# A change to a kernel

A Trainium2 kernel in raw Bass. Each change is traced through the code before it is run; then its result is given, and at the end why.

## The inputs

From the reference program:

~~~python
kernel_name = 'mk_seq_postln_d2_jaxref_r8_4bdee6'
~~~

The reference program's inputs, by name, type and shape:

~~~text
L0_attn_x: float32 [8, 256, 256]
L0_attn_Wq: float32 [16, 128, 256]
L0_attn_Wk: float32 [16, 128, 256]
L0_attn_Wv: float32 [16, 128, 256]
L0_ffn_router_w: float32 [256, 16]
L0_ffn_router_b: float32 [16]
L0_ffn_expert_w: float32 [256, 256]
L0_ffn_expert_b: float32 [256]
L1_attn_W: float32 [512, 256]
L1_attn_b: float32 [512]
L1_ffn_rms_weight: float32 [256]
L1_ffn_router_w: float32 [256, 8]
L1_ffn_w_gate: float32 [8, 256, 128]
L1_ffn_w_up: float32 [8, 256, 128]
L1_ffn_w_down: float32 [8, 128, 256]
L1_ffn_sw_gate: float32 [256, 128]
L1_ffn_sw_up: float32 [256, 128]
L1_ffn_sw_down: float32 [128, 256]
~~~

## The kernel

This version passes the check below. Parts that the changes do not touch are left out, as marked.

~~~python
from contextlib import ExitStack
import concourse.bass as bass
from concourse import mybir
F32 = mybir.dt.float32
BF16 = mybir.dt.bfloat16
I32 = mybir.dt.int32
ACT = mybir.ActivationFunctionType
ALU = mybir.AluOpType
AX = mybir.AxisListType
P = 128
NB, T, C = 8, 256, 256
TT = T // P
NT = NB * TT
HC = 128
# ... lines 15 to 20 left out
NEG = -1.0e30
SCALE = float(HD) ** -0.5
LN_EPS = 1e-5
E0 = 16
TOP = NB * T // E0
BITS = 30
E1, TOP1 = 8, 2
FF = 128
RMS_EPS = 1e-6
# ... lines 30 to 35 stand in the diff
    with ExitStack() as whole:
        def keep(name, shape, dt=F32):
            return whole.enter_context(nc.sbuf_tensor(name, shape, dt))
        m = Kept()
        m.x = keep("x", [P, NT, C])
        m.xT = keep("xT", [P, 2, NB * T])
        m.sg = keep("sg", [P, NT, E0])
        m.ident = keep("ident", [P, P])
        m.half_neg = keep("half_neg", [P, NT])
        m.same = keep("same", [P, NB, E0])
# ... lines 46 to 52 stand in the diff
        m.r1w = keep("r1w", [P, 2, E1])
        m.wg = keep("wg", [P, E1 + 1, 2, FF])
        m.wu = keep("wu", [P, E1 + 1, 2, FF])
        m.wd = keep("wd", [FF, E1 + 1, C])
        attention(nc, m, x_in, Wq, Wk, Wv, r0_w, r0_b, e0_w, e0_b, W1, b1, rms_w, r1_w, w_gate, w_up, w_down,
                  sw_gate, sw_up, sw_down)
        rest_of_layers(nc, m, out)
class Kept:
    pass
def attention(nc, m, x_in, Wq, Wk, Wv, r0_w, r0_b, e0_w, e0_b, W1, b1, rms_w, r1_w, w_gate, w_up, w_down,
              sw_gate, sw_up, sw_down):
    with ExitStack() as ctx:
        x, xT, sg, ident, half_neg = m.x, m.xT, m.sg, m.ident, m.half_neg
        def sb(name, shape, dt=F32):
            return ctx.enter_context(nc.sbuf_tensor(name, shape, dt))
        def psum(name, shape, dt=F32):
            return ctx.enter_context(nc.psum_tensor(name, shape, dt))
        def sem(name):
            return ctx.enter_context(nc.semaphore(name))
        def at_least(eng, s, n):
            if n > 0:
                eng.wait_ge(s, n)
# ... lines 75 to 93 left out
        bst = sb("bst", [P, TT, 6])
        mv = sb("mv", [P, TT, 2])
        rstd = sb("rstd", [P, TT])
        shift = sb("shift", [P, TT])
# ... lines 98 to 105 left out
        ld_w = sem("ld_w")
        ld_x = [sem(f"ld_x{b}") for b in range(NB)]
        consts = sem("consts")
        wT_ps, wT_sb = sem("wT_ps"), sem("wT_sb")
        inT_ps, inT_sb = sem("inT_ps"), sem("inT_sb")
        qkv_ps, part_a, part_r, part_b, parts = sem("qkv_ps"), sem("part_a"), sem("part_r"), sem("part_b"), sem("parts")
        fill_ps, k_sb, q_sb = sem("fill_ps"), sem("k_sb"), sem("q_sb")
        a_ps, a_max = sem("a_ps"), sem("a_max")
        nm_tok, nmT_ps, nmT_sb, nm_rows = sem("nm_tok"), sem("nmT_ps"), sem("nmT_sb"), sem("nm_rows")
        b_ps, b_exp, b_cut, pv_ps, o_sb = sem("b_ps"), sem("b_exp"), sem("b_cut"), sem("pv_ps"), sem("o_sb")
        ot_ps = sem("ot_ps")
        ln_mv, ln_rs, ln_x = sem("ln_mv"), sem("ln_rs"), sem("ln_x")
        xT_ps, xT_sb = sem("xT_ps"), sem("xT_sb")
        lg_ps, lg_in, lg_sub, lg_exp, s_tok = sem("lg_ps"), sem("lg_in"), sem("lg_sub"), sem("lg_exp"), sem("s_tok")
        o_div, added, filled = sem("o_div"), sem("added"), sem("filled")
        dve_c, act_c, pool_c = sem("dve_c"), sem("act_c"), sem("pool_c")
        ld_later, masks = sem("ld_later"), sem("masks")
# ... lines 123 to 137 left out
        block = ctx.enter_context(nc.Block())
        @block.sync
        def _(sp):
            sp.dma_start(x[:, 0:TT, :], x_in[0].rearrange("(n p) c -> p n c", p=P)).then_inc(ld_x[0], 16)
            for i, w in enumerate((Wq, Wk, Wv)):
                sp.dma_start(w_nat[:, i, :], w[:, 0:HD, 0:HC]).then_inc(ld_w, 16)
            sp.dma_start(r0w[:, :, :], r0_w.rearrange("(k p) e -> p k e", p=P)).then_inc(ld_w, 16)
            sp.dma_start(rb0[:, :], r0_b.partition_broadcast(P)).then_inc(ld_w, 16)
# ... lines 146 to 152 stand in the diff
                     (m.r1w[:, :, :], r1_w.rearrange("(k p) e -> p k e", p=P)),
                     (m.wg[:, 0, :, :], sw_gate.rearrange("(k p) f -> p k f", p=P)),
                     (m.wu[:, 0, :, :], sw_up.rearrange("(k p) f -> p k f", p=P)), (m.wd[:, 0, :], sw_down),
                     (m.wg[:, 1:, :, :], w_gate.rearrange("e (k p) f -> p e k f", p=P)),
                     (m.wu[:, 1:, :, :], w_up.rearrange("e (k p) f -> p e k f", p=P)),
                     (m.wd[:, 1:, :], w_down.rearrange("e f c -> f e c"))]
            for dst, src in later:
                sp.dma_start(dst, src, allow_slow_non_contiguous=True).then_inc(ld_later, 16)
            for b in range(NB):
                sp.wait_ge(nmT_sb, b + 1)
# ... lines 163 to 166 left out
            sp.wait_ge(ld_later, 16 * len(later))
        N_LDW = 16 * (3 + 2)
        @block.gpsimd
        def _(pool):
            pool.memset(ident[:, :], 0.0).then_inc(pool_c, 1)
            pool.memset(ident_b[:, :], 0.0).then_inc(pool_c, 1)
            pool.memset(causal[:, :, :], 0.0).then_inc(pool_c, 1)
            pool.memset(half_neg[:, :], -0.5).then_inc(pool_c, 1)
            pool.wait_ge(pool_c, 4)
# ... lines 176 to 180 left out
            pool.memset(m.ones[:, :], 1.0).then_inc(pool_c, 1)
# ... lines 182 to 187 left out
            pool.tensor_copy(m.same[:, 1:, :], m.same[:, 0:1, :].to_broadcast([P, NB - 1, E0])).then_inc(masks, 1)
# ... lines 189 to 191 left out
            def cut(b, u, lo, hi):
                pool.wait_ge(b_exp, 12 * b + 6 * u + hi)
                w = P if lo == 0 else T
                part = probs[:, u, lo:hi, :].rearrange("p c (h t) -> p (c h) t", t=w)[:, :, 0:P]
                pool.affine_select(out=part, in_=part, compare_op=ALU.is_ge, fill=0.0, base=0,
                                   pattern=[[0, 8], [1, P]], channel_multiplier=-1).then_inc(b_cut, 1)
            def add_attn(b):
                for t in range(TT):
                    pool.wait_ge(o_div, TT * b + t + 1)
                    xv = x[:, TT * b + t, 0:HC].rearrange("p (r a d) -> p a r d", a=2, d=HD)
                    pool.tensor_tensor(xv, xv, attn[:, t, :, :, :], ALU.add).then_inc(added, 1)
            def normalise(b):
                pool.wait_ge(ln_mv, b + 1)
                pool.tensor_tensor(rstd[:, :], mv[:, :, 1], half_neg[:, 0:TT], ALU.pow).then_inc(ln_rs, 1)
                pool.wait_ge(ln_rs, 2 * b + 1)
                pool.tensor_tensor(shift[:, :], mv[:, :, 0], rstd[:, :], ALU.mult).then_inc(ln_rs, 1)
                pool.wait_ge(ln_rs, 2 * b + 2)
                for t in range(TT):
                    xv = x[:, TT * b + t, :]
                    pool.tensor_scalar(xv, xv, rstd[:, t:t + 1], shift[:, t:t + 1], ALU.mult, ALU.subtract
                                       ).then_inc(ln_x, 1)
# ... lines 213 to 226 left out
        def _(act):
# ... lines 228 to 236 left out
            def qkv_out(b, t):
                act.wait_ge(qkv_ps, TT * b + t + 1)
                bank = misc[(QKV0 + t) % 2]
# ... lines 240 to 243 left out
                act.copy(vaug[:, b % 3, t, :, 0:HD],
                         bank[:, 2 * P:3 * P].rearrange("p (h d) -> p h d", d=HD)).then_inc(act_c, 1)
# ... lines 246 to 270 left out
            def lg_out(b):
                act.wait_ge(lg_sub, b + 1)
                act.activation(sg[:, TT * b:TT * (b + 1), :], lg[:, :, :], ACT.Exp).then_inc(lg_exp, 1)
# ... lines 274 to 303 left out
        def _(dve):
            ticks = [0]
            def tick(ins):
                ticks[0] += 1
                ins.then_inc(dve_c, 1)
                return ticks[0]
# ... lines 310 to 387 left out
            def statistics(b):
                for t in range(TT):
                    dve.wait_ge(added, TT * b + t + 1)
                    v = tick(dve.bn_stats(bst[:, t, :], x[:, TT * b + t, :]))
                at_least(dve, ln_x, TT * b)
                for t in range(TT):
                    dve.wait_ge(dve_c, v)
                    v = tick(dve.bn_aggr(mv[:, t, :], bst[:, t, :]))
                dve.wait_ge(dve_c, v)
                dve.tensor_scalar(mv[:, :, 1], mv[:, :, 1], LN_EPS, None, ALU.add).then_inc(ln_mv, 1)
# ... lines 398 to 440 left out
        def _(pe):
            pe.wait_ge(consts, N_CONST)
            pe.wait_ge(ld_w, N_LDW)
            for i in range(3):
                mm = pe.transpose(misc[0][:, i * P:(i + 1) * P], w_nat[:, i, :], ident[:, :])
            mm.then_inc(wT_ps, 1)
            pe.wait_ge(wT_sb, 1)
            def scores_a(b, k):
                n = 12 * b + k
                u, c, par, pairs = chunk(k)
                bank = abank[n % 2]
# ... lines 452 to 459 left out
                for j, pair in enumerate(pairs):
                    mm = pe.matmul(bank[:, j * w:(j + 1) * w], qT[:, b % 2, par, pair, t * P:(t + 1) * P],
                                   kT[:, b % 2, pair, 0:w], start=False, stop=True, skip_group_check=True)
                mm.then_inc(a_ps, 1)
            def scores_b(b, k):
                n = 12 * b + k
                u, c, par, pairs = chunk(k)
                bank = bbank[n % 3]
# ... lines 468 to 471 left out
                for j, pair in enumerate(pairs):
                    mm = pe.matmul(bank[:, j * w:(j + 1) * w], kT[:, b % 2, pair, s0:s0 + P],
                                   qT[:, b % 2, par, pair, t0:T], start=True, stop=True)
                mm.then_inc(b_ps, 1)
            def values(b, u):
                pe.wait_ge(b_cut, 4 * b + 2 * u + 2)
                at_least(pe, o_sb, 2 * b + u)
                for par in range(2):
# ... lines 480 to 484 left out
                    for j in range(4):
                        h = 8 * u + 2 * j + par
                        mm = pe.matmul(obank[32 * j:32 * j + 32, par * T + P:(par + 1) * T], vaug[:, b % 3, 1, h, :],
# ... lines 488 to 495 left out
            def nm_rows_T(b):
                free_bank(b + 1, NMT)
                pe.wait_ge(nm_tok, b + 1)
                for t in range(TT):
                    mm = pe.transpose(misc[NMT % 2][:, :].bitcast(BF16)[0:48, t * P:(t + 1) * P],
                                      nm[:, t, :, :, :].rearrange("p a i r -> p (a i r)"), ident_b[:, :])
                mm.then_inc(nmT_ps, 1)
            def o_T(b, t):
# ... lines 504 to 506 left out
                for par in range(2):
                    for u in range(2):
                        g = par * 2 + u
                        mm = pe.transpose(misc[(OT0 + t) % 2][:, g * P:(g + 1) * P],
                                          oT[:, b % 2, u, par, t * P:(t + 1) * P], ident[:, :])
                mm.then_inc(ot_ps, 1)
            def in_tr(b):
                free_bank(b - 1, INT)
                pe.wait_ge(ld_x[b], 16)
                for t in range(TT):
                    mm = pe.transpose(misc[INT % 2][:, t * P:(t + 1) * P], x[:, TT * b + t, 0:HC], ident[:, :])
# ... lines 518 to 523 left out
            def fill(b, f):
# ... lines 525 to 527 left out
                for a in range(2):
                    for r in range(2):
                        for t in range(TT):
                            pair = 2 * f + r
                            mm = pe.transpose(view[:, a, r, t, :],
                                              stack[:, a, t, 2 * pair:2 * pair + 2, :].rearrange("p h d -> p (h d)"),
                                              ident_b[:, :])
                mm.then_inc(fill_ps, 1)
            def x_T(b):
                free_bank(b + 2, XT)
                pe.wait_ge(ln_x, TT * (b + 1))
                for k in range(2):
                    for t in range(TT):
                        mm = pe.transpose(misc[XT % 2][:, (k * TT + t) * P:(k * TT + t + 1) * P],
                                          x[:, TT * b + t, k * P:(k + 1) * P], ident[:, :])
                mm.then_inc(xT_ps, 1)
            def logits(b):
                free_bank(b + 2, LG)
                pe.wait_ge(xT_sb, b + 1)
                for t in range(TT):
                    for k in range(2):
                        mm = pe.matmul(misc[LG % 2][:, t * E0:(t + 1) * E0],
                                       xT[:, k, (TT * b + t) * P:(TT * b + t + 1) * P], r0w[:, k, :],
                                       start=(k == 0), stop=(k == 1))
                mm.then_inc(lg_ps, 1)
# ... lines 553 to 583 left out
def rest_of_layers(nc, m, out):
    with ExitStack() as ctx:
        x, xT, sg, ident, half_neg = m.x, m.xT, m.sg, m.ident, m.half_neg
        def sb(name, shape, dt=F32):
            return ctx.enter_context(nc.sbuf_tensor(name, shape, dt))
        def psum(name, shape, dt=F32):
            return ctx.enter_context(nc.psum_tensor(name, shape, dt))
        def sem(name):
            return ctx.enter_context(nc.semaphore(name))
        def at_least(eng, s, n):
            if n > 0:
                eng.wait_ge(s, n)
# ... lines 596 to 605 left out
        y0 = sb("y0", [P, NT, C])
        w1T = sb("w1T", [P, 2, 2 * C])
        b1h = sb("b1h", [P, 2])
        gate = sb("gate", [P, 2, NB * T])
        val = sb("val", [P, 2, NB * T])
        hid = sb("hid", [P, 2, NB * T])
        bst = sb("bst2", [P, NT, 6])
        mv = sb("mv2", [P, NT, 2])
        rstd = sb("rstd2", [P, NT])
        shift = sb("shift2", [P, NT])
        sq = sb("sq", [P, C])
        ss = sb("ss", [P, NT])
        rr = sb("rr", [P, NT])
        xr = sb("xr", [P, QT, C])
        hT = sb("hT", [P, 2, NB * T])
        lg1 = sb("lg1", [P, QT, E1])
        red = sb("red", [P, QT])
# ... lines 623 to 640 stand in the diff
        sq_ok, ms_ok, xr_ok, xr_ps, hT_ok = sem("sq_ok"), sem("ms_ok"), sem("xr_ok"), sem("xr_ps"), sem("hT_ok")
        lg_ps, lg_rd, lg_sub, lg_exp, w_ok = sem("lg1_ps"), sem("lg1_rd"), sem("lg1_sub"), sem("lg1_exp"), sem("w_ok")
# ... lines 643 to 696 stand in the diff
                act.wait_ge(w1_ps, k + 1)
                act.copy(w1T[:, k, :], mm[k][:, :]).then_inc(w1_sb, 1)
            act.mul(b1h[:, :], m.b1[:, 0:2], 0.5).then_inc(act_c, 1)
            for i in range(NT // 2):
                act.wait_ge(y0_ps, i + 1)
                act.copy(y0[:, 2 * i:2 * i + 2, :], mm[i % 4][:, :].rearrange("p (n c) -> p n c", n=2)
                         ).then_inc(y0_sb, 1)
            act.wait_ge(act_c, 1)
            def x2_out(q):
# ... lines 706 to 723 stand in the diff
                for k in range(2):
                    act.wait_ge(xr_ps, 2 * q + k + 1)
                    act.activation(hT[:, k, QN * q:QN * (q + 1)], tr[k][:, :], ACT.Copy,
                                   scale=m.rms[:, k:k + 1]).then_inc(hT_ok, 1)
# ... lines 728 to 746 stand in the diff
            def tick(ins):
                ticks[0] += 1
                ins.then_inc(dve_c, 1)
                return ticks[0]
            dve.wait_ge(pr_ps, 1)
            dve.tensor_copy(prob[:, :, :], tr[0][:, 0:2 * P].rearrange("p (j t) -> p j t", j=2)).then_inc(pr_sb, 1)
            dve.memset(cand[:, :], 1 << (BITS - 1)).then_inc(cand_ok, 1)
            dve.wait_ge(pr_sb, 1)
            for r in range(BITS):
# ... lines 756 to 758 left out
                dve.tensor_scalar(over[:, :, :].rearrange("p j t -> p (j t)"),
                                  prob[:, :, :].rearrange("p j t -> p (j t)"), cand[:, :].bitcast(F32), None,
                                  ALU.is_ge, ALU.add, accum_out=cnt[:, 0:1]).then_inc(counted, 1)
# ... lines 762 to 764 left out
                dve.wait_ge(dve_c, v)
                dve.scalar_tensor_tensor(cand[:, :], flip[:, :], bit >> 1, cand[:, :], ALU.bitwise_xor,
                                         ALU.bitwise_xor).then_inc(cand_ok, 1)
            dve.wait_ge(cand_ok, BITS + 1)
# ... lines 769 to 775 left out
            dve.wait_ge(counted, BITS + 1)
            for j in range(2):
                v = tick(dve.tensor_tensor_scan(nth[:, j, :], m.ones[:, :], tie[:, j, :], 0.0, ALU.mult, ALU.add))
            dve.wait_ge(totals, BITS + 1)
            v = tick(dve.tensor_copy(tot[:, :], tr[1][:, 2:7]))
            dve.wait_ge(dve_c, v)
            v = tick(dve.tensor_scalar(lim[:, 0:1], tot[:, 0:1], -1.0, float(TOP), ALU.mult, ALU.add))
            dve.wait_ge(dve_c, v)
            v = tick(dve.tensor_tensor(lim[:, 1:2], lim[:, 0:1], tot[:, 1:2], ALU.subtract))
            dve.wait_ge(dve_c, v)
            v = tick(dve.tensor_tensor(lim[:, :], lim[:, :], tot[:, 3:5], ALU.subtract))
            dve.wait_ge(dve_c, v)
            for j in range(2):
                v = tick(dve.scalar_tensor_tensor(tie[:, j, :], nth[:, j, :], lim[:, j:j + 1], tie[:, j, :],
                                                  ALU.is_le, ALU.mult))
            dve.wait_ge(dve_c, v)
            v = tick(dve.tensor_tensor(over[:, :, :], over[:, :, :], tie[:, :, :], ALU.add))
            dve.wait_ge(dve_c, v)
            dve.tensor_tensor(over[:, :, :], over[:, :, :], prob[:, :, :], ALU.mult).then_inc(chosen, 1)
            dve.wait_ge(g_ps, 1)
            dve.tensor_reduce(gsum[:, :].rearrange("p (j c) -> p j c", j=2),
                              tr[0][:, 0:2 * P].rearrange("p (j c e) -> p j c e", j=2, e=E0), AX.X, ALU.add
                              ).then_inc(g_sb, 1)
# ... lines 799 to 823 stand in the diff
                                                   ALU.add)
                    w.then_inc(scanned, 1)
            def add_hidden(q):
                for i in range(2):
                    dve.wait_ge(h_ps, 2 * q + i + 1)
                    xv = x[:, QT * q + 2 * i:QT * q + 2 * i + 2, :]
                    dve.tensor_tensor(xv, xv, tr[i][:, :].rearrange("p (n c) -> p n c", n=2), ALU.add
                                      ).then_inc(h_add, 1)
                dve.wait_ge(h_add, 2 * (q + 1))
                statistics(1, q)
            def mean_square(q):
# ... lines 835 to 849 stand in the diff
                v = tick(dve.reciprocal(red[:, :], red[:, :]))
                dve.wait_ge(dve_c, v)
                v = tick(dve.tensor_tensor(p1[:, :, :], p1[:, :, :], red[:, :].unsqueeze(2).to_broadcast(wide),
                                           ALU.mult))
                dve.wait_ge(dve_c, v)
                for n in range(QT):
                    v = tick(dve.max(top[:, n, :], p1[:, n, :]))
                dve.wait_ge(dve_c, v)
                v = tick(dve.tensor_tensor(red[:, :], top[:, :, 0], top[:, :, 1], ALU.add))
                v = tick(dve.memset(top[:, :, TOP1:], -1.0))
                dve.wait_ge(dve_c, v)
                v = tick(dve.reciprocal(red[:, :], red[:, :]))
                wv = w1[:, QT * q:QT * (q + 1), :]
                for n in range(QT):
                    v = tick(dve.match_replace(out=w1[:, QT * q + n, :], in_to_replace=top[:, n, :],
                                               in_values=p1[:, n, :], imm_value=0.0))
# ... lines 866 to 889 stand in the diff
                        dve.wait_ge(dn_ps, 2 * i + t // 2 + 1)
# ... lines 891 to 911 stand in the diff
                w = pe.transpose(tr[0][:, j * P:(j + 1) * P],
                                 sg[:, NB * j:NB * (j + 1), :].rearrange("p c e -> p (c e)"), ident[:, :])
            w.then_inc(pr_ps, 1)
            for k in range(2):
                for d in range(4):
# ... lines 917 to 944 stand in the diff
            pe.wait_ge(chosen, 1)
# ... lines 946 to 986 stand in the diff
                            w = pe.transpose(tr[i][:, (2 * t + k) * P:(2 * t + k + 1) * P],
                                             hid[:, k, n * P:(n + 1) * P], ident[:, :])
# ... lines 989 to 1031 stand in the diff
                        at_least(pe, dn_add, QT * (i - 1) + t + 2)
                    w = pe.matmul(dn[t // 2][:, (t % 2) * C:(t % 2 + 1) * C], act_in[:, i % 2, t * P:(t + 1) * P],
# ... lines 1034 to 1044 stand in the diff
def kernel(**inputs):
    import numpy as np
    import concourse.bacc as bacc
    from concourse.bass_utils import run_bass_kernel_spmd
    nc = bacc.Bacc("TRN2", target_bir_lowering=False, num_devices=1)
    arrays, args = {}, []
    for name in INPUTS:
        a = np.ascontiguousarray(inputs[name])
        arrays[f"in_{name}"] = a
        args.append(nc.dram_tensor(f"in_{name}", a.shape, mybir.dt.from_np(a.dtype), kind="ExternalInput").ap())
# ... lines 1055 to 1057 left out
~~~

## The check

Each version is built for the chip and then run in the instruction-level simulator with its race detector on. The run must end, and the outputs must be finite and agree with the reference within bounds. A version can fail by a data race, a semaphore race, a deadlock, NaN or inf, wrong values, a read of memory that it has not written, or a refusal by the build. The simulator fills memory that was never written with NaN and refuses most reads of bytes that still belong to an earlier tile. The race detector takes semaphore waits and drains, with what follows from them, as order. Queue order serves between TensorE's matmuls and transposes, except in the row-tile case below; on another engine it does not order a compute instruction's write after an earlier compute instruction's read, whatever the distance. It also counts as data races, when nothing orders them, two engines on one PSUM bank and 32-partition quadrant, reads included; two matmuls from different row tiles of one tiling mode into one bank and quadrant; and two Pool instructions in which different Q7 cores both read or both write the same 16 partitions, the cores being counted from each operand's start partition. A wait on an engine's compute instruction covers its earlier compute instructions. Most reads of SBUF or PSUM bytes last written under another tensor's name are refused, padding included.

## Change 1, to the kernel above

~~~diff
--- before.py
+++ after.py
@@ -30,6 +30,9 @@
 Q = 4
 QT = NT // Q
 QN = QT * P
+ON_DVE = QT // 2
+BEGIN = (0, 1, 2, 16)
+FIRST_EXPERT = 12
 MISC = 12
 def program(nc, x_in, Wq, Wk, Wv, r0_w, r0_b, e0_w, e0_b, W1, b1, rms_w, r1_w, w_gate, w_up, w_down,
             sw_gate, sw_up, sw_down, out):
@@ -46,7 +49,7 @@
         m.before = keep("before", [P, NB, E0])
         m.ones = keep("ones", [P, P])
         m.e0w = keep("e0w", [P, 2, C])
-        m.e0b = keep("e0b", [1, C])
+        m.e0b = keep("e0b", [P, C])
         m.w1_nat = keep("w1_nat", [P, 4, C])
         m.b1 = keep("b1s", [P, 4])
         m.rms = keep("rms", [P, 2])
@@ -146,7 +149,7 @@
             for b in range(1, NB):
                 sp.dma_start(x[:, TT * b:TT * (b + 1), :],
                              x_in[b].rearrange("(n p) c -> p n c", p=P)).then_inc(ld_x[b], 16)
-            later = [(m.e0w[:, :, :], e0_w.rearrange("(k p) c -> p k c", p=P)), (m.e0b[:, :], e0_b.unsqueeze(0)),
+            later = [(m.e0w[:, :, :], e0_w.rearrange("(k p) c -> p k c", p=P)), (m.e0b[:, :], e0_b.partition_broadcast(P)),
                      (m.w1_nat[:, :, :], W1.rearrange("(n p) c -> p n c", p=P)),
                      (m.b1[:, :], b1.rearrange("(n p) -> p n", p=P)),
                      (m.rms[:, :], rms_w.rearrange("(k p) -> p k", p=P)),
@@ -623,18 +626,22 @@
         p1 = sb("p1", [P, QT, E1])
         top = sb("top", [P, QT, E1])
         w1 = sb("w1", [P, NT, E1])
-        sil = sb("sil", [P, 2, QN])
+        half = sb("half", [P, 2, QN])
         act_in = sb("act_in", [P, 2, QN])
         tr = [psum(f"tr{i}", [P, 512]) for i in range(2)]
         mm = [psum(f"mm{i}", [P, 512]) for i in range(4)]
+        zb, gb, ub = mm[0:2], mm[2], mm[3]
         dn = [psum(f"dn{i}", [P, 512]) for i in range(2)]
+        y0_ok = sem("y0_ok")
         pr_ps, pr_sb, w1_ps, w1_sb = sem("pr_ps"), sem("pr_sb"), sem("w1_ps"), sem("w1_sb")
         cand_ok, counted, totals = sem("cand_ok"), sem("counted"), sem("totals")
         y0_ps, y0_sb = sem("y0_ps"), sem("y0_sb")
         chosen, g_ps, g_sb = sem("chosen"), sem("g_ps"), sem("g_sb")
         ln_mv = [sem(f"ln{i}_mv") for i in range(3)]
-        ln_rs = sem("ln_rs2")
-        ln_x = [sem(f"ln{i}_x") for i in range(3)]
+        ln_rs = [sem(f"ln{i}_rs") for i in range(3)]
+        rr_ok = sem("rr_ok")
+        ln_dve = [sem(f"ln{i}_dve") for i in range(3)]
+        ln_act = [sem(f"ln{i}_act") for i in range(3)]
         x2_ps, x2_sb = sem("x2_ps"), sem("x2_sb")
         z_ps, z_sb, g_ok, scanned, h_ps, h_add = (sem("z_ps"), sem("z_sb"), sem("g_ok"), sem("scanned"),
                                                   sem("h_ps"), sem("h_add"))
@@ -643,54 +650,100 @@
         gu_ps, sil_ok, act_ok, dn_ps, dn_add = sem("gu_ps"), sem("sil_ok"), sem("act_ok"), sem("dn_ps"), sem("dn_add")
         dve_c, act_c, pool_c = sem("dve_c2"), sem("act_c2"), sem("pool_c2")
         stored = sem("stored")
+        mul_ok = sem("mul_ok")
         EX = E1 + 1
+        (ADD, NORM, TURN, LIN0, LIN1, SCAN, HID, NORM1, RMS, TURN1, ROUTE0, ROUTE1) = range(12)
+        STAGES = 12
+        steps = []
+        for t in range(FIRST_EXPERT + Q * EX + 1):
+            stages = [(t - b, q) for q, b in enumerate(BEGIN) if 0 <= t - b < STAGES]
+            steps.append((t - FIRST_EXPERT, stages))
+        tr_uses = []
+        for _, stages in steps:
+            for g, q in stages:
+                if g in (TURN, HID, TURN1, ROUTE0):
+                    tr_uses.append((g, q))
+        tr_read = {TURN: x2_sb, HID: h_add, TURN1: hT_ok}
         block = ctx.enter_context(nc.Block())
+        def tr_free(pe, g, q, i):
+            k = tr_uses.index((g, q))
+            if k == 0:
+                return pe.wait_ge(g_sb, 1)
+            before = tr_uses[:k] if i == 0 else [u for u in tr_uses[:k] if u[0] != ROUTE0]
+            if not before:
+                return pe.wait_ge(g_sb, 1)
+            pg, pq = before[-1]
+            if pg == ROUTE0:
+                pe.wait_ge(lg_sub, pq + 1)
+            else:
+                pe.wait_ge(tr_read[pg], 2 * pq + i + 1)
+        def follow(emit_stage, emit_expert):
+            for i, stages in steps:
+                if 0 <= i <= Q * EX:
+                    emit_expert(i, lambda: [emit_stage(g, q) for g, q in stages])
+                else:
+                    for g, q in stages:
+                        emit_stage(g, q)
+        def normalise(eng, i, q, tiles):
+            eng.wait_ge(ln_rs[i], 2 * (q + 1))
+            for n in tiles:
+                n += QT * q
+                if eng is nc.scalar:
+                    w = nc.scalar.activation(x[:, n, :], x[:, n, :], ACT.Identity, bias=shift[:, n:n + 1],
+                                             scale=rstd[:, n:n + 1])
+                else:
+                    w = eng.tensor_scalar(x[:, n, :], x[:, n, :], rstd[:, n:n + 1], shift[:, n:n + 1], ALU.mult,
+                                          ALU.add)
+                w.then_inc((ln_act if eng is nc.scalar else ln_dve)[i], 1)
+        def normed(eng, i, q):
+            eng.wait_ge(ln_dve[i], ON_DVE * (q + 1))
+            eng.wait_ge(ln_act[i], (QT - ON_DVE) * (q + 1))
         @block.sync
         def _(sp):
             for q in range(Q):
-                sp.wait_ge(ln_x[2], QT * (q + 1))
+                normed(sp, 2, q)
                 for h in range(2):
                     sp.dma_start(out[2 * q + h].rearrange("(n p) c -> p n c", p=P),
                                  x[:, QT * q + TT * h:QT * q + TT * (h + 1), :]).then_inc(stored, 16)
             sp.wait_ge(stored, 16 * NB)
         @block.gpsimd
         def _(pool):
-            rs = [0]
-            def normalise(i, q):
+            for i in range(NT // 2):
+                pool.wait_ge(y0_sb, i + 1)
+                yv = y0[:, 2 * i:2 * i + 2, :]
+                pool.tensor_tensor(yv, yv, m.e0b[:, :].unsqueeze(1).to_broadcast([P, 2, C]), ALU.add
+                                   ).then_inc(y0_ok, 1)
+            def scales(i, q):
                 n0, n1 = QT * q, QT * (q + 1)
                 pool.wait_ge(ln_mv[i], q + 1)
-                pool.tensor_tensor(rstd[:, n0:n1], mv[:, n0:n1, 1], half_neg[:, 0:QT], ALU.pow).then_inc(ln_rs, 1)
-                pool.wait_ge(ln_rs, rs[0] + 1)
-                pool.tensor_tensor(shift[:, n0:n1], mv[:, n0:n1, 0], rstd[:, n0:n1], ALU.mult).then_inc(ln_rs, 1)
-                pool.wait_ge(ln_rs, rs[0] + 2)
-                rs[0] += 2
-                for n in range(n0, n1):
-                    pool.tensor_scalar(x[:, n, :], x[:, n, :], rstd[:, n:n + 1], shift[:, n:n + 1], ALU.mult,
-                                       ALU.subtract).then_inc(ln_x[i], 1)
-            def sigmoid(q):
-                for k in range(2):
-                    pool.wait_ge(z_sb, 4 * q + k + 1)
-                    gv = gate[:, k, QN * q:QN * (q + 1)]
-                    pool.tensor_scalar(gv, gv, 0.5, 0.5, ALU.mult, ALU.add).then_inc(g_ok, 1)
+                if i > 0:
+                    normed(pool, i - 1, q)
+                pool.tensor_tensor(rstd[:, n0:n1], mv[:, n0:n1, 1], half_neg[:, 0:QT], ALU.pow
+                                   ).then_inc(ln_rs[i], 1)
+                pool.wait_ge(ln_rs[i], 2 * q + 1)
+                pool.tensor_tensor(shift[:, n0:n1], mv[:, n0:n1, 0], rstd[:, n0:n1], ALU.mult).then_inc(ln_rs[i], 1)
+            def sigmoid(q, k):
+                pool.wait_ge(z_sb, 4 * q + 2 * k + 1)
+                gv = gate[:, k, QN * q:QN * (q + 1)]
+                pool.tensor_scalar(gv, gv, 0.5, 0.5, ALU.mult, ALU.add).then_inc(g_ok, 1)
             def over_rms(q):
                 n0, n1 = QT * q, QT * (q + 1)
                 pool.wait_ge(ms_ok, q + 1)
-                pool.tensor_tensor(rr[:, n0:n1], ss[:, n0:n1], half_neg[:, 0:QT], ALU.pow).then_inc(pool_c, 1)
-                pool.wait_ge(pool_c, q + 1)
-                at_least(pool, xr_ps, 2 * q)
-                for n in range(n0, n1):
-                    pool.tensor_scalar(xr[:, n - n0, :], x[:, n, :], rr[:, n:n + 1], None, ALU.mult
-                                       ).then_inc(xr_ok, 1)
-            for s in range(Q + 2):
-                if s < Q:
-                    normalise(0, s)
-                    sigmoid(s)
-                if 0 <= s - 1 < Q:
-                    normalise(1, s - 1)
-                if 0 <= s - 2 < Q:
-                    over_rms(s - 2)
-            for q in range(Q):
-                normalise(2, q)
+                pool.tensor_tensor(rr[:, n0:n1], ss[:, n0:n1], half_neg[:, 0:QT], ALU.pow).then_inc(rr_ok, 1)
+            def stage(g, q):
+                if g == ADD:
+                    scales(0, q)
+                elif g in (LIN0, LIN1):
+                    sigmoid(q, g - LIN0)
+                elif g == HID:
+                    scales(1, q)
+                elif g == RMS:
+                    over_rms(q)
+            def expert(i, side):
+                if i > 0 and i % EX == 0:
+                    scales(2, i // EX - 1)
+                side()
+            follow(stage, expert)
         @block.scalar
         def _(act):
             for k in range(2):
@@ -706,18 +759,16 @@
                 for k in range(2):
                     act.wait_ge(x2_ps, 2 * q + k + 1)
                     act.copy(xT[:, k, QN * q:QN * (q + 1)], tr[k][:, :]).then_inc(x2_sb, 1)
-            def squash(q):
-                for d in range(4):
-                    act.wait_ge(z_ps, 4 * q + d + 1)
-                    if d < 2:
-                        act.activation(gate[:, d, QN * q:QN * (q + 1)], mm[d][:, :], ACT.Tanh, bias=b1h[:, d:d + 1],
-                                       scale=0.5).then_inc(z_sb, 1)
-                    else:
-                        act.activation(val[:, d - 2, QN * q:QN * (q + 1)], mm[d][:, :], ACT.Tanh,
-                                       bias=m.b1[:, d:d + 1]).then_inc(z_sb, 1)
+            def squash(q, k):
+                act.wait_ge(z_ps, 4 * q + 2 * k + 1)
+                act.activation(gate[:, k, QN * q:QN * (q + 1)], zb[0][:, :], ACT.Tanh, bias=b1h[:, k:k + 1],
+                               scale=0.5).then_inc(z_sb, 1)
+                act.wait_ge(z_ps, 4 * q + 2 * k + 2)
+                act.activation(val[:, k, QN * q:QN * (q + 1)], zb[1][:, :], ACT.Tanh,
+                               bias=m.b1[:, 2 + k:3 + k]).then_inc(z_sb, 1)
             def squares(q):
+                normed(act, 1, q)
                 for n in range(QT * q, QT * (q + 1)):
-                    act.wait_ge(ln_x[1], n + 1)
                     at_least(act, sq_ok, n)
                     act.activation(sq[:, :], x[:, n, :], ACT.Square, accum_out=ss[:, n:n + 1]).then_inc(sq_ok, 1)
             def hT_out(q):
@@ -728,19 +779,29 @@
             def lg_out(q):
                 act.wait_ge(lg_sub, q + 1)
                 act.activation(p1[:, :, :], lg1[:, :, :], ACT.Exp).then_inc(lg_exp, 1)
-            for s in range(Q + 2):
-                if s < Q:
-                    x2_out(s)
-                    squash(s)
-                if 0 <= s - 1 < Q:
-                    squares(s - 1)
-                if 0 <= s - 2 < Q:
-                    hT_out(s - 2)
-                    lg_out(s - 2)
-            for i in range(Q * EX):
-                act.wait_ge(gu_ps, 2 * i + 1)
-                at_least(act, act_ok, i - 1)
-                act.activation(sil[:, i % 2, :], mm[2 * (i % 2)][:, :], ACT.Silu).then_inc(sil_ok, 1)
+            def stage(g, q):
+                if g == NORM:
+                    normalise(act, 0, q, range(ON_DVE, QT))
+                elif g == TURN:
+                    x2_out(q)
+                elif g in (LIN0, LIN1):
+                    squash(q, g - LIN0)
+                elif g == NORM1:
+                    normalise(act, 1, q, range(ON_DVE, QT))
+                    squares(q)
+                elif g == TURN1:
+                    hT_out(q)
+                elif g == ROUTE0:
+                    lg_out(q)
+            def expert(i, side):
+                if i < Q * EX:
+                    act.wait_ge(gu_ps, 2 * i + 1)
+                    at_least(act, act_ok, i - 1)
+                    act.activation(half[:, i % 2, :], gb[:, :], ACT.Tanh, scale=0.5).then_inc(sil_ok, 1)
+                if i > 0 and i % EX == 0:
+                    normalise(act, 2, i // EX - 1, range(ON_DVE, QT))
+                side()
+            follow(stage, expert)
         @block.vector
         def _(dve):
             ticks = [0]
@@ -799,25 +860,25 @@
             dve.wait_ge(g_sb, 1)
             def statistics(i, q):
                 n0, n1 = QT * q, QT * (q + 1)
-                v = 0
                 for n in range(n0, n1):
                     v = tick(dve.bn_stats(bst[:, n, :], x[:, n, :]))
+                dve.wait_ge(dve_c, v)
                 for n in range(n0, n1):
-                    dve.wait_ge(dve_c, v - (n1 - 1 - n) if n == n0 else v)
-                    w = tick(dve.bn_aggr(mv[:, n, :], bst[:, n, :]))
-                dve.wait_ge(dve_c, w)
+                    v = tick(dve.bn_aggr(mv[:, n, :], bst[:, n, :]))
+                dve.wait_ge(dve_c, v)
+                tick(dve.tensor_scalar(mv[:, n0:n1, 0], mv[:, n0:n1, 0], -1.0, None, ALU.mult))
                 dve.tensor_scalar(mv[:, n0:n1, 1], mv[:, n0:n1, 1], LN_EPS, None, ALU.add).then_inc(ln_mv[i], 1)
             def add_experts(q):
-                dve.wait_ge(y0_sb, QT // 2 * (q + 1))
+                dve.wait_ge(y0_ok, QT // 2 * (q + 1))
                 for n in range(QT * q, QT * (q + 1)):
                     v = tick(dve.scalar_tensor_tensor(x[:, n, :], y0[:, n, :], gsum[:, n:n + 1], x[:, n, :],
                                                       ALU.mult, ALU.add))
                 dve.wait_ge(dve_c, v)
                 statistics(0, q)
             def recur(q):
-                dve.wait_ge(g_ok, 2 * (q + 1))
-                dve.wait_ge(z_sb, 4 * (q + 1))
                 for k in range(2):
+                    dve.wait_ge(g_ok, 2 * q + k + 1)
+                    dve.wait_ge(z_sb, 4 * q + 2 * k + 2)
                     for h in range(2):
                         at = slice(QN * q + T * h, QN * q + T * (h + 1))
                         w = dve.tensor_tensor_scan(hid[:, k, at], gate[:, k, at], val[:, k, at], 0.0, ALU.mult,
@@ -835,15 +896,22 @@
                 n0, n1 = QT * q, QT * (q + 1)
                 dve.wait_ge(sq_ok, n1)
                 dve.tensor_scalar(ss[:, n0:n1], ss[:, n0:n1], 1.0 / C, RMS_EPS, ALU.mult, ALU.add).then_inc(ms_ok, 1)
-            def route(q):
-                wide = [P, QT, E1]
+            def over_rms(q):
+                dve.wait_ge(rr_ok, q + 1)
+                at_least(dve, xr_ps, 2 * q)
+                for t in range(QT):
+                    n = QT * q + t
+                    dve.tensor_scalar(xr[:, t, :], x[:, n, :], rr[:, n:n + 1], None, ALU.mult).then_inc(xr_ok, 1)
+            wide = [P, QT, E1]
+            def route_in(q):
                 dve.wait_ge(lg_ps, q + 1)
                 at_least(dve, w_ok, q)
-                z = mm[0][:, 0:QT * E1].rearrange("p (n e) -> p n e", e=E1)
+                z = tr[0][:, 0:QT * E1].rearrange("p (n e) -> p n e", e=E1)
                 v = tick(dve.tensor_reduce(red[:, :], z, AX.X, ALU.max))
                 dve.wait_ge(dve_c, v)
                 dve.tensor_tensor(lg1[:, :, :], z, red[:, :].unsqueeze(2).to_broadcast(wide), ALU.subtract
                                   ).then_inc(lg_sub, 1)
+            def route_out(q):
                 dve.wait_ge(lg_exp, q + 1)
                 v = tick(dve.tensor_reduce(red[:, :], p1[:, :, :], AX.X, ALU.add))
                 dve.wait_ge(dve_c, v)
@@ -866,24 +934,39 @@
                 dve.wait_ge(dve_c, v)
                 v = tick(dve.tensor_tensor(wv, p1[:, :, :], wv, ALU.subtract))
                 dve.wait_ge(dve_c, v)
-                dve.tensor_tensor(wv, wv, red[:, :].unsqueeze(2).to_broadcast(wide), ALU.mult).then_inc(w_ok, 1)
-            for s in range(Q + 2):
-                if s < Q:
-                    add_experts(s)
-                    recur(s)
-                if 0 <= s - 1 < Q:
-                    add_hidden(s - 1)
-                    mean_square(s - 1)
-                if 0 <= s - 2 < Q:
-                    route(s - 2)
+                dve.scalar_tensor_tensor(wv, wv, 0.5, red[:, :].unsqueeze(2).to_broadcast(wide), ALU.mult, ALU.mult
+                                         ).then_inc(w_ok, 1)
+            def stage(g, q):
+                if g == ADD:
+                    add_experts(q)
+                elif g == NORM:
+                    normalise(dve, 0, q, range(ON_DVE))
+                elif g == SCAN:
+                    recur(q)
+                elif g == HID:
+                    add_hidden(q)
+                elif g == NORM1:
+                    normalise(dve, 1, q, range(ON_DVE))
+                elif g == RMS:
+                    mean_square(q)
+                elif g == TURN1:
+                    over_rms(q)
+                elif g == ROUTE0:
+                    route_in(q)
+                elif g == ROUTE1:
+                    route_out(q)
             def gated(i):
+                h = half[:, i % 2, :]
                 dve.wait_ge(sil_ok, i + 1)
+                dve.scalar_tensor_tensor(h, h, 1.0, gb[:, :], ALU.add, ALU.mult).then_inc(mul_ok, 1)
                 dve.wait_ge(gu_ps, 2 * (i + 1))
                 at_least(dve, dn_ps, 2 * (i - 1))
-                dve.tensor_tensor(act_in[:, i % 2, :], sil[:, i % 2, :], mm[2 * (i % 2) + 1][:, :], ALU.mult
-                                  ).then_inc(act_ok, 1)
-            def add_down(q, e):
-                i = EX * q + e
+                dve.wait_ge(mul_ok, i + 1)
+                dve.tensor_tensor(act_in[:, i % 2, :], h, ub[:, :], ALU.mult).then_inc(act_ok, 1)
+            def add_down(i):
+                q, e = divmod(i, EX)
+                if e == 1:
+                    dve.wait_ge(w_ok, q + 1)
                 for t in range(QT):
                     n = QT * q + t
                     if t % 2 == 0:
@@ -891,21 +974,20 @@
                     if e > 0:
                         dve.wait_ge(dn_add, QT * (i - 1) + t + 1)
                     d = dn[t // 2][:, (t % 2) * C:(t % 2 + 1) * C]
-                    if e == 0:
-                        w = dve.tensor_tensor(x[:, n, :], x[:, n, :], d, ALU.add)
-                    else:
-                        w = dve.scalar_tensor_tensor(x[:, n, :], d, w1[:, n, e - 1:e], x[:, n, :], ALU.mult, ALU.add)
-                    w.then_inc(dn_add, 1)
-            dve.wait_ge(w_ok, Q)
-            for i in range(Q * EX + 1):
+                    share = 0.5 if e == 0 else w1[:, n, e - 1:e]
+                    dve.scalar_tensor_tensor(x[:, n, :], d, share, x[:, n, :], ALU.mult, ALU.add
+                                             ).then_inc(dn_add, 1)
+            def expert(i, side):
                 if i < Q * EX:
                     gated(i)
                 if i > 0:
-                    q, e = divmod(i - 1, EX)
-                    add_down(q, e)
-                    if e == EX - 1:
-                        dve.wait_ge(dn_add, QT * i)
-                        statistics(2, q)
+                    add_down(i - 1)
+                side()
+                if i > 0 and i % EX == 0:
+                    dve.wait_ge(dn_add, QT * i)
+                    statistics(2, i // EX - 1)
+                    normalise(dve, 2, i // EX - 1, range(ON_DVE))
+            follow(stage, expert)
         @block.tensor
         def _(pe):
             for j in range(2):
@@ -917,28 +999,23 @@
                     w = pe.transpose(mm[k][:, d * P:(d + 1) * P], m.w1_nat[:, d, k * P:(k + 1) * P], ident[:, :])
                 w.then_inc(w1_ps, 1)
             def y0_piece(k):
-                n, part = divmod(k, 3)
+                n, part = divmod(k, 2)
                 i = n // 2
-                dst = mm[i % 4][:, (n % 2) * C:(n % 2 + 1) * C]
                 if n % 2 == 0 and part == 0:
                     pe.wait_ge(w1_sb, 2)
                     at_least(pe, y0_sb, i - 3)
-                if part == 0:
-                    pe.matmul(dst, m.ones[0:1, :], m.e0b[:, :], start=True, stop=False)
-                else:
-                    w = pe.matmul(dst, xT[:, part - 1, n * P:(n + 1) * P], m.e0w[:, part - 1, :], start=False,
-                                  stop=(part == 2))
-                    if part == 2 and n % 2 == 1:
-                        w.then_inc(y0_ps, 1)
+                w = pe.matmul(mm[i % 4][:, (n % 2) * C:(n % 2 + 1) * C], xT[:, part, n * P:(n + 1) * P],
+                              m.e0w[:, part, :], start=(part == 0), stop=(part == 1))
+                if part == 1 and n % 2 == 1:
+                    w.then_inc(y0_ps, 1)
             same = m.same[:, :, :].rearrange("p c e -> p (c e)")
             before = m.before[:, :, :].rearrange("p c e -> p (c e)")
             for r in range(BITS):
                 pe.wait_ge(counted, r + 1)
                 at_least(pe, cand_ok, r)
                 pe.matmul(tr[1][:, r % 2:r % 2 + 1], same, cnt[:, 0:1], start=True, stop=True).then_inc(totals, 1)
-                for k in range(2 * r, 2 * r + 2):
-                    if k < 3 * NT:
-                        y0_piece(k)
+                for k in range(2 * NT * r // BITS, 2 * NT * (r + 1) // BITS):
+                    y0_piece(k)
             pe.wait_ge(counted, BITS + 1)
             pe.matmul(tr[1][:, 2:5], same, cnt[:, :], start=True, stop=True)
             pe.matmul(tr[1][:, 5:7], before, cnt[:, 1:3], start=True, stop=True).then_inc(totals, 1)
@@ -946,41 +1023,29 @@
             for j in range(2):
                 w = pe.transpose(tr[0][:, j * P:(j + 1) * P], over[:, j, :], ident[:, :])
             w.then_inc(g_ps, 1)
+            pe.wait_ge(y0_sb, NT // 2)
             def x2_T(q):
-                pe.wait_ge(ln_x[0], QT * (q + 1))
-                if q == 0:
-                    pe.wait_ge(g_sb, 1)
+                normed(pe, 0, q)
                 for k in range(2):
-                    if q == 1:
-                        pe.wait_ge(x2_sb, k + 1)
-                    if q >= 2:
-                        at_least(pe, h_add, 2 * (q - 2) + k + 1)
-                    if q >= 3:
-                        at_least(pe, hT_ok, 2 * (q - 3) + k + 1)
+                    tr_free(pe, TURN, q, k)
                     for t in range(QT):
                         w = pe.transpose(tr[k][:, t * P:(t + 1) * P], x[:, QT * q + t, k * P:(k + 1) * P],
                                          ident[:, :])
                     w.then_inc(x2_ps, 1)
-            def linear(q):
-                for d in range(4):
-                    for k in range(2):
-                        if d == 0:
-                            pe.wait_ge(x2_sb, 2 * q + k + 1)
-                        if k == 0:
-                            at_least(pe, z_sb, 4 * (q - 1) + d + 1)
-                            if q == 0:
-                                pe.wait_ge(y0_sb, NT // 2)
-                            if q >= 3 and d == 0:
-                                pe.wait_ge(lg_sub, q - 2)
-                        w = pe.matmul(mm[d][:, :], w1T[:, k, d * P:(d + 1) * P], xT[:, k, QN * q:QN * (q + 1)],
-                                      start=(k == 0), stop=(k == 1))
+            def linear(q, k):
+                for j in range(2):
+                    d = 2 * j + k
+                    at_least(pe, z_sb, 4 * q + 2 * k + j - 1)
+                    for c in range(2):
+                        if k == 0 and j == 0:
+                            pe.wait_ge(x2_sb, 2 * q + c + 1)
+                        w = pe.matmul(zb[j][:, :], w1T[:, c, d * P:(d + 1) * P], xT[:, c, QN * q:QN * (q + 1)],
+                                      start=(c == 0), stop=(c == 1))
                     w.then_inc(z_ps, 1)
             def hidden_T(q):
                 pe.wait_ge(scanned, 2 * (q + 1))
-                pe.wait_ge(x2_sb, 2 * min(q + 2, Q))
                 for i in range(2):
-                    if q >= 2:
-                        pe.wait_ge(hT_ok, 2 * (q - 2) + i + 1)
+                    tr_free(pe, HID, q, i)
                     for t in range(2):
                         for k in range(2):
                             n = QT * q + 2 * i + t
@@ -989,43 +1054,43 @@
                     w.then_inc(h_ps, 1)
             def h_T(q):
                 pe.wait_ge(xr_ok, QT * (q + 1))
-                pe.wait_ge(h_add, 2 * min(q + 2, Q))
                 for k in range(2):
+                    tr_free(pe, TURN1, q, k)
                     for t in range(QT):
                         w = pe.transpose(tr[k][:, t * P:(t + 1) * P], xr[:, t, k * P:(k + 1) * P], ident[:, :])
                     w.then_inc(xr_ps, 1)
             def logits(q):
                 pe.wait_ge(hT_ok, 2 * (q + 1))
-                pe.wait_ge(z_sb, 4 * min(q + 3, Q))
-                at_least(pe, lg_sub, q)
+                tr_free(pe, ROUTE0, q, 0)
                 for t in range(QT):
                     for k in range(2):
                         n = QT * q + t
-                        w = pe.matmul(mm[0][:, t * E1:(t + 1) * E1], hT[:, k, n * P:(n + 1) * P], m.r1w[:, k, :],
+                        w = pe.matmul(tr[0][:, t * E1:(t + 1) * E1], hT[:, k, n * P:(n + 1) * P], m.r1w[:, k, :],
                                       start=(k == 0), stop=(k == 1))
                 w.then_inc(lg_ps, 1)
-            for s in range(Q + 2):
-                if s < Q:
-                    x2_T(s)
-                    linear(s)
-                if 0 <= s - 1 < Q:
-                    hidden_T(s - 1)
-                if 0 <= s - 2 < Q:
-                    h_T(s - 2)
-                    logits(s - 2)
-            def gate_up(q, e):
-                i = EX * q + e
-                if i == 0:
-                    pe.wait_ge(lg_sub, Q)
-                at_least(pe, sil_ok, i - 1)
-                at_least(pe, act_ok, i - 1)
-                for j, weights in enumerate((m.wg, m.wu)):
+            def stage(g, q):
+                if g == TURN:
+                    x2_T(q)
+                elif g in (LIN0, LIN1):
+                    linear(q, g - LIN0)
+                elif g == HID:
+                    hidden_T(q)
+                elif g == TURN1:
+                    h_T(q)
+                elif g == ROUTE0:
+                    logits(q)
+            def gate_up(i):
+                q, e = divmod(i, EX)
+                if e == 0:
+                    pe.wait_ge(hT_ok, 2 * (q + 1))
+                for j, (bank, weights, free) in enumerate(((gb, m.wg, mul_ok), (ub, m.wu, act_ok))):
+                    at_least(pe, free, i)
                     for k in range(2):
-                        w = pe.matmul(mm[2 * (i % 2) + j][:, :], weights[:, e, k, :], hT[:, k, QN * q:QN * (q + 1)],
+                        w = pe.matmul(bank[:, :], weights[:, e, k, :], hT[:, k, QN * q:QN * (q + 1)],
                                       start=(k == 0), stop=(k == 1))
                     w.then_inc(gu_ps, 1)
-            def down(q, e):
-                i = EX * q + e
+            def down(i):
+                e = i % EX
                 pe.wait_ge(act_ok, i + 1)
                 for t in range(QT):
                     if t % 2 == 0:
@@ -1034,11 +1099,13 @@
                                   m.wd[:, e, :], start=True, stop=True)
                     if t % 2 == 1:
                         w.then_inc(dn_ps, 1)
-            for i in range(Q * EX + 1):
+            def expert(i, side):
                 if i < Q * EX:
-                    gate_up(*divmod(i, EX))
+                    gate_up(i)
+                side()
                 if i > 0:
-                    down(*divmod(i - 1, EX))
+                    down(i - 1)
+            follow(stage, expert)
 INPUTS = ["L0_attn_x", "L0_attn_Wq", "L0_attn_Wk", "L0_attn_Wv", "L0_ffn_router_w", "L0_ffn_router_b",
           "L0_ffn_expert_w", "L0_ffn_expert_b", "L1_attn_W", "L1_attn_b", "L1_ffn_rms_weight", "L1_ffn_router_w",
           "L1_ffn_w_gate", "L1_ffn_w_up", "L1_ffn_w_down", "L1_ffn_sw_gate", "L1_ffn_sw_up", "L1_ffn_sw_down"]
~~~

### Trace

1. The hunks, in order.
 - Constants `ON_DVE`, `BEGIN = (0, 1, 2, 16)` and `FIRST_EXPERT = 12`.
 - `e0b` becomes `[P, C]`, with a broadcast load.
 - `sil` becomes `half`; `zb`, `gb` and `ub` alias the banks `mm[0:2]`, `mm[2]` and `mm[3]`; semaphores `y0_ok`, `ln_rs[i]`, `rr_ok`, `ln_dve`, `ln_act` and `mul_ok` are new.
 - A schedule of twelve stages, with `tr_free` and `follow`; `normalise` is split between two engines.
 - Pool adds the bias to `y0`; its `scales` replaces its normalise.
 - ScalarE gets `squash` per k and Tanh in place of Silu.
 - VectorE gets `over_rms`, `route_in` and `route_out`, a two-step `gated` and a new `expert` order.
 - TensorE gets `y0_piece` in two parts, logits in `tr[0]`, and a new `expert` order.

2. Bias path. `m.e0b` is filled under its own name by a DMA on `ld_later`, and the sync engine waits for all of those in the first block. Pool adds it to `y0` after `y0_sb >= i + 1`. `add_experts(q)` waits `y0_ok >= 2 * (q + 1)`, two pairs per q. All operands are SBUF, so Pool may read them. Closed.

3. `y0_piece`. The range `2 * NT * r // BITS` runs 0 to 32 over 30 trips, covering 16 tiles by 2 parts. Bank `i % 4` is reused after `y0_sb >= i - 3`, which covers copy i-4. The odd tile's `start` clears the bank's bits only after the even tile has finished, and the Trainium skill's PSUM page says that the data stays. Closed.

4. Schedule by hand. Stage g of q runs at t = BEGIN[q] + g, and the expert index is t - 12. For q = 0, 1, 2 the TURN1 stage (9) falls at t = 9, 10, 11, where i is negative. For q = 3 the stages run t = 16 to 27, which is i = 4 to 15, inside the expert loop.

5. `tr` banks. The uses are TURN 0, 1, 2; HID 0, 1, 2; TURN1 0; ROUTE0 0; TURN1 1; ROUTE0 1; TURN1 2; ROUTE0 2; TURN 3; HID 3; TURN1 3; ROUTE0 3. For TURN1 1, bank 0 waits `lg_sub >= 1` and bank 1 waits `hT_ok >= 2`. For TURN 3, the waits are `lg_sub >= 3` and `hT_ok >= 6`. Each is the last reader of that bank. Closed.

6. `linear`. Its use number is m = 4q + 2k + j, bank `zb[j]`. It waits `z_sb >= m - 1`, so read m-2 is done. LIN0 and LIN1 come out in the order (0,0), (0,1), (1,0), (1,1), (2,0), (2,1), (3,0), (3,1), so the counts agree. `d = 2 * j + k` gives gate k, then value k, as `squash` expects. Closed.

7. Normalisation. The mean is negated before `ln_mv`, so shift is -mean * rstd and `ALU.add` is right. `scales(i, q)` with i > 0 waits `normed(i - 1, q)` before it overwrites `rstd`. VectorE's half of x reaches `over_rms` through `ln_dve`, ScalarE's `squares`, `sq_ok`, `mean_square`, Pool and `rr_ok`. Closed.

8. Gating. (1 + tanh(g/2)) * g is twice Silu, and the 0.5 share, or the 0.5 folded into `w1`, undoes it. Each instruction has one PSUM tensor input. `gb` is freed by `mul_ok >= i`, `ub` by `act_ok >= i`, and `half[i % 2]` by `act_ok >= i - 1`. Closed on values and races.

9. Can a stage placed in the expert loop block its own engine's partner? VectorE's order in `expert(i)` is `gated(i)`, `add_down(i - 1)`, `side()`. TensorE's order is `gate_up(i)`, `side()`, `down(i - 1)`. So a TensorE side stage must not need a VectorE side stage of the same i, because VectorE reaches its side only after the dn results that TensorE issues after its own side. The q = 3 stages are tested one at a time.
 - TURN at t = 18 needs `ln_dve[0]` from NORM at t = 17: earlier.
 - LIN0 and LIN1 at t = 19 and 20 need only `x2_sb` and `z_sb` from ScalarE, which does not wait for VectorE there.
 - HID at t = 22 needs `scanned`, from SCAN at t = 21: earlier.
 - TURN1 at t = 25 is stage 9 on both engines.

10. TURN1 with q = 3, i = 13. TensorE runs `gate_up(13)`, then `h_T(3)`, whose first line is `pe.wait_ge(xr_ok, QT * (q + 1))`, that is 16. Only VectorE's `over_rms` increments `xr_ok`, four per q; after q = 0, 1, 2 it stands at 12. VectorE's dispatch has `elif g == TURN1: over_rms(q)`, so the last four come in the side of the same i = 13.

11. VectorE at i = 13. `gated(13)` needs `sil_ok >= 14`, `gu_ps >= 28` and `dn_ps >= 24`. `gate_up(13)` gives the second and `down(11)`, issued at i = 12, gives the third; ScalarE gives `sil_ok` after gate 13. So `gated(13)` completes. Then `add_down(12)`, at t = 0, executes `dve.wait_ge(dn_ps, 2 * i + t // 2 + 1)`, that is 25. `dn_ps` gets two per `down`, so downs 0 to 11 leave 24. The 25th increment belongs to `down(12)`, which TensorE places after `side()` in `expert(13)`, behind the wait for `xr_ok >= 16`.

12. Can anything else break the ring? No other printed line increments `xr_ok` or `dn_ps`, and each engine's waits stand in its own stream. TensorE waits for VectorE's `over_rms(3)`, and VectorE waits for TensorE's `down(12)`. The ring does not depend on timing. For q = 0, 1, 2 it does not appear, since at t = 9 to 11 no `add_down` stands in front.

13. Remaining places. ROUTE0 at t = 26 needs `hT_ok` from ScalarE and would not form a ring itself. `route_in(q)` waits `w_ok >= q`, and ROUTE1 of q-1 is emitted first at t = 11 and 12. `add_down` waits `w_ok >= q + 1` at e = 1, long after the routing. Nothing here fails sooner.

14. Weighing. Races, space, operands and values closed in the printed lines. The ring at i = 13 is certain on every schedule: TensorE stops at `xr_ok` 12 of 16 and VectorE at `dn_ps` 24 of 25. The forecast is a deadlock partway through the expert loop.

Verdict before the run: it deadlocks (chance of passing: 3 in 100).

### Result

The version deadlocked.

~~~text
DeadlockException: Deadlock detected!
simulate(): machine quiescent with 7 timeline(s) still parked — deadlock:
  Core 0: PE waits for DVE, DVE waits for PE.
  Core 0: PE is stuck at I-5661 (EventSemaphore, just before kernel.py:1060): xr_ok (Sem188) is 12 and must be >= 16. DVE I-4696 (TensorScalarPtr, kernel.py:904) would add 1, but comes 7 instructions after I-4685, where DVE is stuck; 3 more instructions would add to it.
  Core 0: DVE is stuck at I-4685 (EventSemaphore, just before kernel.py:978): dn_ps (Sem199) is 24 and must be >= 25. PE I-5674 (Matmult, kernel.py:1098) would add 1, but comes 11 instructions after I-5661, where PE is stuck; 47 more instructions would add to it.
  Core 0: SP is stuck at I-3530 (EventSemaphore, just before kernel.py:706): ln2_dve (Sem174) is 2 and must be >= 4. DVE I-4823 (TensorScalarPtr, kernel.py:695) would add 1, but comes 85 instructions after I-4685, where DVE is stuck; 5 more instructions would add to it.
  Core 0: PL is stuck at I-3632 (EventSemaphore, just before kernel.py:721): ln2_mv (Sem167) is 1 and must be >= 2. DVE I-4821 (TensorScalarPtr, kernel.py:870) would add 1, but comes 84 instructions after I-4685, where DVE is stuck; 2 more instructions would add to it.
  Core 0: ACT is stuck at I-3845 (Activation, kernel.py:777): xr_ps (Sem189) is 6 and must be >= 7. PE I-5665 (Matmult, kernel.py:1060) would add 1, but comes 4 instructions after I-5661, where PE is stuck; 1 more instruction would add to it.
~~~

## Trying a fix

Steps 10 to 12 found it: PE stops in `h_T(3)` at `xr_ok` 12 of 16, DVE in `add_down(12)` at `dn_ps` 24 of 25. TensorE's `expert` must issue `down(i - 1)` before `side()`, matching VectorE's order; the parked SP, PL and ACT only follow.

~~~diff
--- before.py
+++ after.py
@@ -1103,7 +1103,7 @@
                 if i < Q * EX:
                     gate_up(i)
-                side()
                 if i > 0:
                     down(i - 1)
+                side()
             follow(stage, expert)
 INPUTS = ["L0_attn_x", "L0_attn_Wq", "L0_attn_Wk", "L0_attn_Wv", "L0_ffn_router_w", "L0_ffn_router_b",
~~~

`down(12)` now needs only `act_ok >= 13` and sums from `add_down(11)`, both before VectorE's side at i = 13, so `over_rms(3)` is reached and `h_T(3)` follows. HID and ROUTE0 on VectorE need TensorE's side of the same step, which needs only earlier VectorE stages. At i = 9 the normalisation chain needs no later TensorE work. No wait, count or space changes; a race hidden behind the deadlock is the remaining risk. Chance of passing: 88 in 100.

The patched version passed the check.

The run confirms that moving TensorE's `side()` behind `down(i - 1)` cures the deadlock and that no race or wrong value stood behind it; the patched version was not run on a chip. No wait was added. Given up is the chance for TensorE's side stages to run while `down(i - 1)` waits for `dn_add`; its wait for `act_ok >= i` was already met in `gate_up(i)`. Putting VectorE's `side()` ahead of `add_down(i - 1)` is another place to break the ring, not run, so the "must" in the try is too strict.

## Why change 1 failed

Each engine issues its own stream in order, so side work on one engine must not wait for side work on another that stands behind a wait for something which the first engine issues only after its own side work. The code's semaphore waits give this rule. In the starting kernel every `h_T` stood in a loop before the first `down`, which protected these lines. A chip would hang too: the Trainium skill's hang page lists unsatisfiable semaphore waits as a cause.

The trace in hindsight. The forecast of the deadlock was right; steps 9 to 11 decided it.

One side remark in step 9 is false: ScalarE "does not wait for VectorE there". Before its side at i = 7 (step 19 of the schedule), ScalarE executes `at_least(act, act_ok, i - 1)`, which is 6, and VectorE's `gated` increments `act_ok`. That wait is met by `gated(5)`, two expert indices earlier, so LIN0 and LIN1 still form no ring.

The failing run left values and later races open. The patched version, which differs only in the place of `side()` on TensorE, passed on both.

To carry over. When side work is interleaved into loops on two engines, compare on each engine where the side work stands relative to the hand-off between them, and run by hand every iteration whose side stage makes one engine wait for the other's side. Here the first is not enough: at i = 10 VectorE's `add_hidden(3)` waits for TensorE's `hidden_T(3)` and forms no ring, while i = 13 does.
